# A change to a kernel

A Trainium2 kernel in raw Bass. Each change is traced through the code before it is run; then its result is given, and at the end why.

## The inputs

From the reference program:

~~~python
kernel_name = 'mk_audio_tower_d1_tok_audfeat2048_r4_5f5965'
~~~

The reference program's inputs, by name, type and shape:

~~~text
x: float32 [64, 250, 64]
L0_tok_W: float32 [1024, 512]
L0_tok_b: float32 [512]
L0_tok_g1: float32 [1024]
L0_tok_b1: float32 [1024]
L0_tok_g2: float32 [512]
L0_tok_b2: float32 [512]
L0_attn_Wq: float32 [512, 512]
L0_attn_Wk: float32 [512, 512]
L0_attn_Wv: float32 [512, 512]
L0_attn_Wo: float32 [512, 512]
L0_attn_gamma: float32 [32]
L0_attn_beta: float32 [32]
L0_ffn_gate_w: float32 [64, 512]
L0_ffn_w_gate: float32 [64, 512, 352]
L0_ffn_w_up: float32 [64, 512, 352]
L0_ffn_w_down: float32 [64, 352, 512]
L0_ffn_sw_gate: float32 [512, 704]
L0_ffn_sw_up: float32 [512, 704]
L0_ffn_sw_down: float32 [704, 512]
~~~

## The kernel

This version passes the check below. Parts that the changes do not touch are left out, as marked.

~~~python
from contextlib import ExitStack
import concourse.bass as bass
from concourse import mybir
ALU = mybir.AluOpType
ACT = mybir.ActivationFunctionType
AX = mybir.AxisListType
F32 = mybir.dt.float32
F16 = mybir.dt.float16
U32 = mybir.dt.uint32
P = 128
SEQ = 15
TILE = 8 * SEQ
EPS_TOK, EPS = 1e-6, 1e-5
TOP = 6
CAP = 64
BANK = 512
def build(nc, x, w_tok, b_tok, g1, b1, g2, b2, wq_t, wk_t, wv_t, wo_t, gamma, beta, gate_t,
          w_gate, w_up, w_down, sw_gate, sw_up, sw_down, out):
    TOK, IN = x.shape
    HID = w_tok.shape[1]
    TILES = TOK // TILE
    PAIRS = TILES // 2
    KI, KH = IN // P, HID // P
    D = gamma.shape[0]
    HEADS = HID // D
    E, _, I = w_gate.shape
    IC = [(c * P, min(P, I - c * P)) for c in range(-(-I // P))]
    SI = sw_gate.shape[1]
    ROW = HID + E
    ALL = TOK + CAP
    HALF = PAIRS * TILE
    EPAIRS = E // 2
    ROUND = 4
    ROUNDS = EPAIRS // ROUND
    SPAN = 32
    SH = SI // 2
    HC = [(c * P, min(P, SH - c * P)) for c in range(-(-SH // P))]
    assert ROUNDS == TILES and SH <= BANK
    table = nc.dram_tensor("table", [ALL, ROW], F32).ap()
    ctx = ExitStack()
    with ctx:
        def sb(name, shape, dt=F32):
            return ctx.enter_context(nc.sbuf_tensor(name, shape, dt))
        start = {}
        def sem(name, first=0):
            s = ctx.enter_context(nc.semaphore(name))
            start[name] = first
            return s
        def done(eng, s, n, each=1):
            eng.wait_ge(s, (n + 1) * each + start[s.name])
        def reusable(eng, s, n, depth):
            assert start[s.name] >= depth
            eng.wait_ge(s, n + 1 + start[s.name] - depth)
        def held(eng, s, value, carrier):
            eng.wait_ge(s, value)
            eng.sem_inc(carrier, 1)
        bank = [ctx.enter_context(nc.psum_tensor(f"bank{i}", [P, BANK], F32)) for i in range(8)]
        H = sb("H", [TILE, TILES, HID])
# ... lines 59 to 61 left out
        GU = 2 * KH * I
        WD = 2 * len(IC) * HID
        def ring_slot(t):
            d = t[:, 0:WD].rearrange("p (e c n) -> p e c n", e=2, c=len(IC))
            g = t[:, WD:WD + GU].rearrange("p (e c i) -> p e c i", e=2, c=KH)
            u = t[:, WD + GU:RING].rearrange("p (e c i) -> p e c i", e=2, c=KH)
            return g, u, d
        RING = 2 * GU + WD
        ring0 = sb("ring0", [P, RING])
        WORDS = KI * HID + 4 * KH * HID
        wmem = sb("wmem", [P, WORDS])
        wt = wmem[:, 0:KI * HID].rearrange("p (c n) -> p c n", c=KI)
        def attn_w(i):
            a = KI * HID + i * KH * HID
            return wmem[:, a:a + KH * HID].rearrange("p (c n) -> p c n", c=KH)
        wq, wk, wv, wo = (attn_w(i) for i in range(4))
        assert KH * SI <= KI * HID and KH * SI + 2 * len(HC) * HID <= 3 * KH * HID
        swg = wmem[:, 0:KH * SI].rearrange("p (c n) -> p c n", c=KH)
        swu = wmem[:, KI * HID:KI * HID + KH * SI].rearrange("p (c n) -> p c n", c=KH)
# ... lines 81 to 84 left out
        WORK = 21300
# ... lines 86 to 88 left out
        def carve(part, words):
            a = work_words[part]
            work_words[part] += words
            assert work_words[part] <= WORK - (2 * GU if part == 0 else RING), (part, work_words)
            return work[:, a:a + words]
        oh = carve(0, CAP * E // 2).bitcast(F16).rearrange("p (h s a) -> p h s a", h=2, s=CAP)
        slot_no = carve(0, CAP * EPAIRS // 2).bitcast(F16).rearrange("p (s a) -> p s a", s=CAP)
        listed = carve(0, 2 * BANK)
        b2r = carve(0, HID)
# ... lines 98 to 105 left out
        DENSE_EARLY = work_words[0]
# ... lines 107 to 141 left out
        FAR = 1024.0
        CHOICE_FLOOR = -87.3
        logits_now = sb("logits_now", [TILE, E])
        choice = sb("choice", [TILE, E])
        best = sb("best", [TILE, 8])
        besti = sb("besti", [TILE, 8], U32)
        bestf = sb("bestf", [TILE, 8])
        expert_no = sb("expert_no", [TILE, E])
        equal = sb("equal", [TILE, E, TOP])
        mask = sb("mask", [TILE, E], F16)
        before = sb("before", [TILE, E], F16)
        place = sb("place", [TILE, 2, EPAIRS], F16)
        upper = sb("upper", [TILE, TILE], F16)
        ones_b = sb("ones_b", [TILE, TILE], F16)
        token_no = sb("token_no", [TILE, SPAN], F16)
        own_slot = sb("own_slot", [P, SPAN])
        empty_row = sb("empty_row", [P, 1])
        out_half = sb("out_half", [P, 1])
        rowsum = sb("rowsum", [TILE, TILES])
        token = sb("token", [P, EPAIRS])
        row_f = sb("row_f", [P, EPAIRS])
        row_in = sb("row_in", [P, EPAIRS], U32)
        row_out = sb("row_out", [P, EPAIRS], U32)
        list_in = sb("list_in", [P, ROUND], U32)
        list_out = sb("list_out", [P, ROUND], U32)
        w_now = sb("w_now", [P, ROUND])
        w_tok_in = sem("w_tok_in")
        w_qkv_in = sem("w_qkv_in")
        w_o_in = sem("w_o_in")
        small_in = sem("small_in")
        rows_in = sem("rows_in")
        x_in = sem("x_in")
        carry_p = sem("carry_p")
        carry_v = sem("carry_v")
        consts = sem("consts")
        consts_v = sem("consts_v")
        x_st = sem("x_st"); x_mv = sem("x_mv"); x_sd = sem("x_sd"); x_rs = sem("x_rs")
        x_n = sem("x_n")
        x_tp = sem("x_tp")
        x_ev = sem("x_ev")
        h_mm = sem("h_mm", 1)
        h_add = sem("h_add", 1)
        h_st = sem("h_st"); h_mv = sem("h_mv"); h_sd = sem("h_sd"); h_rs = sem("h_rs")
        h_nm = sem("h_nm"); h_g = sem("h_g"); h_b = sem("h_b")
        a_st = sem("a_st"); a_mv = sem("a_mv"); a_sd = sem("a_sd"); a_rs = sem("a_rs")
        a_ok = sem("a_ok")
        a_tp = sem("a_tp", 1)
        a_ev = sem("a_ev")
        qkv_mm = sem("qkv_mm", 3)
        v_ev = sem("v_ev")
        qk_g = sem("qk_g")
        qk_b = sem("qk_b")
        qk_s = sem("qk_s"); qk_m = sem("qk_m"); qk_c = sem("qk_c")
        qk_sq = sem("qk_sq"); qk_v = sem("qk_v", 1); qk_sd = sem("qk_sd"); qk_r = sem("qk_r")
        qk_ok = sem("qk_ok")
        qk_tp = sem("qk_tp", 2)
        k_ev = sem("k_ev", 2)
        q_ev = sem("q_ev", 2)
        s_mm = sem("s_mm", 4)
        s_sq = sem("s_sq", 4)
        s_ok = sem("s_ok")
        pv_mm = sem("pv_mm", 1)
        z_add = sem("z_add"); z_inv = sem("z_inv")
        o_ok = sem("o_ok", 2)
        o_mm = sem("o_mm", 1)
        r_add = sem("r_add")
        r_st = sem("r_st"); r_mv = sem("r_mv"); r_sd = sem("r_sd"); r_rs = sem("r_rs")
        x2_ok = sem("x2_ok")
        x2_out = sem("x2_out")
        x2_tp = sem("x2_tp", 1)
        x2_ev = sem("x2_ev")
        lg_mm = sem("lg_mm", 1)
        lg_ev = sem("lg_ev", 2)
        x2T_ev = sem("x2T_ev", 2)
        sw_in = sem("sw_in")
        zero_out = sem("zero_out")
        rt = sem("rt")
        place_mm = sem("place_mm")
        idx_mm = sem("idx_mm", 1)
        list_add = sem("list_add", 3)
        rt_exp = sem("rt_exp")
        sc = sem("sc")
        score_out = sem("score_out")
        ls = sem("ls")
        h_out = sem("h_out")
        PIECES = 7
        w_in = [[sem(f"w_in{i}_{k}") for k in range(PIECES)] for i in range(2)]
        xg_in = [sem(f"xg_in{i}") for i in range(ROUND)]
        w_cp = sem("w_cp")
        xg_tp = sem("xg_tp", 2)
        xg_ev = sem("xg_ev", 1)
        g_mm = sem("g_mm", 2)
        u_mm = sem("u_mm", 2)
        silu = sem("silu", 2)
        h_ok = sem("h_ok", 1)
        h_tp = sem("h_tp", 2)
        hT_ev = sem("hT_ev", 1)
        y_mm = sem("y_mm", 2)
        y_ev = sem("y_ev", 1)
        added = sem("added")
        added_all = sem("added_all", 4)
        sx_cp = sem("sx_cp")
        sgu_mm = sem("sgu_mm")
        s_silu = sem("s_silu")
        sh_ok = sem("sh_ok")
        sh_tp = sem("sh_tp", 2)
        shT_ev = sem("shT_ev", 1)
        sy_mm = sem("sy_mm", 1)
        sy_ev = sem("sy_ev", 1)
        s_added = sem("s_added", 1)
        list_cp = sem("list_cp")
        list_out_cp = sem("list_out_cp")
        mem_zero = sem("mem_zero")
        merged = sem("merged")
        def tile_rows(a, t, c):
            return a[bass.ds(t * TILE, TILE), :].rearrange("t (c q) -> t c q", c=c)
        gamma_row = gamma.rearrange("(a d) -> a d", a=1)
        beta_row = beta.rearrange("(a d) -> a d", a=1)
        def piece(sp, i, k, pair):
            g, u, d = wring[i]
            n = I // P
            if k < 4:
                w, src, h = ((g, w_gate), (u, w_up))[k // 2] + (k % 2,)
                to, of = w[:, h], src[bass.ds(2 * pair + h, 1)].rearrange("e (p c) i -> p (e c) i", p=P)
            elif k < 6:
                h = k - 4
                to = d[:, h, 0:n, :]
                of = w_down[bass.ds(2 * pair + h, 1), 0:n * P, :].rearrange("e (c p) n -> p (e c) n", p=P)
            else:
                to = d[0:I - n * P, :, n, :]
                of = w_down[bass.ds(2 * pair, 2), n * P:I, :].rearrange("e p n -> p e n")
            sp.dma_start(to, of).then_inc(w_in[i][k], 16)
        def load_pair(sp, i, pair):
            for k in range(PIECES):
                piece(sp, i, k, pair)
        AHEAD = 3
        def load_pair_again(sp, i, pair, turn_no):
            for k in range(PIECES):
                if k in (0, 2):
                    done(sp, (g_mm, None, u_mm)[k], pair)
                if k == 4:
                    done(sp, y_mm, pair)
                j, before = (i, turn_no + 1) if k >= AHEAD else (1 - i, turn_no + i)
                sp.wait_ge(w_in[j][(k - AHEAD) % PIECES], 16 * before + 16)
                piece(sp, i, k, pair + 2)
        def heads(v):
            return v[0:TILE, :].rearrange("p (h d) -> p h d", d=D)
        def bcast_head(r):
            return r[:, :].unsqueeze(1).to_broadcast([TILE, HEADS, D])
        def per_head(s):
            return s.unsqueeze(2).to_broadcast([TILE, 2 * HEADS, D])
        RT_MASK, RT_PLACE, RT_ONE_HOT, RT_STEPS = 8, 9, 11, 12
        RT_CHOICE = 3
        LISTED = 5
        ZEROED = 16 * (2 + ALL // (2 * P))
        block = ctx.enter_context(nc.Block())
        @block.sync
        def _(sp):
            sp.dma_start(xin[0:TILE], tile_rows(x, 0, KI)).then_inc(x_in, 16)
            sp.dma_start(g1c[:, :], g1).then_inc(small_in, 16)
            sp.dma_start(b1c[:, :], b1).then_inc(small_in, 16)
            for c in (0, KI // 2):
                sp.dma_start(wt[:, c:c + KI // 2, :],
                             w_tok[c * P:(c + KI // 2) * P, :].rearrange("(c p) n -> p c n", p=P))\
                    .then_inc(w_tok_in, 16)
            sp.dma_start(b_row[0:TILE, :], b_tok.to_broadcast([TILE, HID])).then_inc(rows_in, 16)
            sp.dma_start(g2r[0:TILE, :], g2.to_broadcast([TILE, HID])).then_inc(rows_in, 16)
            sp.dma_start(b2r[0:TILE, :], b2.to_broadcast([TILE, HID])).then_inc(rows_in, 16)
            sp.dma_start(gam[:, :], gamma_row.to_broadcast([TILE, D])).then_inc(rows_in, 16)
            sp.dma_start(bet[:, :], beta_row.to_broadcast([TILE, D])).then_inc(rows_in, 16)
            done(sp, x_tp, 0)
            sp.dma_start(xin[0:TILE], tile_rows(x, 1, KI)).then_inc(x_in, 16)
            for w, s in ((wq, wq_t), (wk, wk_t), (wv, wv_t)):
                sp.dma_start(w, s.rearrange("(p c) n -> p c n", p=P)).then_inc(w_qkv_in, 16)
            sp.dma_start(wo, wo_t.rearrange("(c p) n -> p c n", p=P)).then_inc(w_o_in, 16)
            sp.dma_start(gt[:, :, :], gate_t.rearrange("(p c) n -> p c n", p=P)).then_inc(w_o_in, 16)
            load_pair(sp, 0, 0)
            def dense_turn(t, more):
                if more:
                    done(sp, x_tp, t + 1)
                    sp.dma_start(xin[0:TILE], tile_rows(x, t + 2, KI)).then_inc(x_in, 16)
                done(sp, r_add, t)
                sp.dma_start(out[bass.ds(t * TILE, TILE), :].rearrange("t (a n) -> t a n", a=1),
                             H[:, bass.ds(t, 1), :]).then_inc(h_out, 16)
                done(sp, x2_ok, t)
                sp.dma_start(table[bass.ds(t * TILE, TILE), 0:HID].rearrange("t (c q) -> t c q", c=KH),
                             x2[0:TILE]).then_inc(x2_out, 16)
            dense_turn(0, True)
            sp.wait_ge(zero_out, ZEROED)
            for k in range(4):
                piece(sp, 1, k, 1)
            with sp.Fori(1, TILES - 2) as t:
                dense_turn(t, True)
            done(sp, h_mm, TILES - 1)
            sp.dma_start(swg, sw_gate.rearrange("(p c) n -> p c n", p=P)).then_inc(sw_in, 16)
            dense_turn(TILES - 2, False)
            done(sp, qkv_mm, 3 * TILES - 1)
            sp.dma_start(swu, sw_up.rearrange("(p c) n -> p c n", p=P)).then_inc(sw_in, 16)
            for h in range(2):
                a, n, c = h * SH, SH // P, h * len(HC)
                sp.dma_start(swd[:, c:c + n, :], sw_down[a:a + n * P, :].rearrange("(c p) n -> p c n", p=P))\
                    .then_inc(sw_in, 16)
                sp.dma_start(swd[0:SH - n * P, c + n, :], sw_down[a + n * P:a + SH, :]).then_inc(sw_in, 16)
            done(sp, o_mm, TILES - 1)
            for k in range(4, PIECES):
                piece(sp, 1, k, 1)
            dense_turn(TILES - 1, False)
            sp.wait_ge(sc, 3)
            sp.dma_start(table[0:TOK, HID:ROW].rearrange("(t p) e -> p t e", p=TILE), logits[:, :, :])\
                .then_inc(score_out, 16)
            with sp.Fori(0, EPAIRS // 2 - 1) as j:
                for i in range(2):
                    load_pair_again(sp, i, 2 * j + i, j)
            sp.wait_ge(merged, 16)
        @block.gpsimd
        def _(pool):
            def pool_done(s, n):
                held(pool, s, n + 1 + start[s.name], carry_p)
            for s in (added_all, s_added):
                pool.sem_inc(s, start[s.name])
            nc.gpsimd.memset(ident[:, :], 0.0)
            nc.gpsimd.memset(seen[:, :], 1.0)
            nc.gpsimd.memset(upper[:, :], 1.0).then_inc(consts, 1)
            pool.wait_ge(consts, 1)
            nc.gpsimd.affine_select(out=ident[:, :], in_=ident[:, :], compare_op=ALU.not_equal, fill=1.0,
                                    base=0, pattern=[[-1, P]], channel_multiplier=1).then_inc(consts, 1)
            nc.gpsimd.affine_select(out=upper[:, :], in_=upper[:, :], compare_op=ALU.is_gt, fill=0.0,
                                    base=0, pattern=[[1, TILE]], channel_multiplier=-1).then_inc(consts, 1)
            v = seen[:, :].rearrange("k (b i) -> k b i", i=SEQ)
            for n, (pat, base, cm) in enumerate((([[-SEQ, TILE // SEQ], [0, SEQ]], 0, 1),
                                                 ([[SEQ, TILE // SEQ], [0, SEQ]], SEQ - 1, -1),
                                                 ([[SEQ, TILE // SEQ], [1, SEQ]], 0, -1))):
                nc.gpsimd.affine_select(out=v, in_=v, compare_op=ALU.is_ge, fill=0.0, base=base,
                                        pattern=pat, channel_multiplier=cm).then_inc(consts, 1)
                pool.wait_ge(consts, 4 + n)
            nc.gpsimd.iota(expert_no[:, :], pattern=[[1, E]], base=0, channel_multiplier=0,
                           allow_small_or_imprecise_dtypes=True)
            nc.gpsimd.iota(token_no[:, :], pattern=[[0, SPAN]], base=1, channel_multiplier=1,
                           allow_small_or_imprecise_dtypes=True)
            nc.gpsimd.iota(empty_row[:, :], pattern=[[0, 1]], base=TOK + 1, channel_multiplier=1,
                           allow_small_or_imprecise_dtypes=True)
            nc.gpsimd.iota(slot_no[0:TILE], pattern=[[1, CAP], [0, EPAIRS]], base=-int(FAR), channel_multiplier=0,
                           allow_small_or_imprecise_dtypes=True)
            nc.gpsimd.memset(before[:, :], 0.0)
            nc.gpsimd.memset(listed, 0.0)
            nc.gpsimd.memset(qB, 0.0).then_inc(consts, 1)
            pool.wait_ge(rows_in, 80)
            def add_beta(t):
                for b in range(2):
                    pool_done(qk_g, 2 * t + b)
                    half = qk[0:TILE, b * HID:(b + 1) * HID].rearrange("p (h d) -> p h d", d=D)
                    nc.gpsimd.tensor_tensor(half, half, bcast_head(bet), ALU.add).then_inc(qk_b, 1)
            def mask_scores(t):
                for g in range(KH):
                    pool_done(s_sq, t * KH + g)
                    v4 = att[0:TILE, g, :].rearrange("p (j q) -> p j q", j=4)
                    nc.gpsimd.tensor_tensor(v4, v4, seen[:, :].unsqueeze(1).to_broadcast([TILE, 4, TILE]),
                                            ALU.mult).then_inc(s_ok, 1)
            pool.wait_ge(w_o_in, 32)
            nc.gpsimd.memset(zeros, 0.0).then_inc(mem_zero, 1)
            pool.wait_ge(mem_zero, 1)
            pool.dma_start(table[TOK:ALL, :], zeros[0:CAP, 0:ROW]).then_inc(zero_out, 16)
            pool.dma_start(out[TOK:ALL, :], zeros[0:CAP, 0:HID]).then_inc(zero_out, 16)
            for a in range(ALL, 2 * ALL, 2 * P):
                pool.dma_start(out[a:a + 2 * P, :].rearrange("(p r) n -> p (r n)", p=P), zeros).then_inc(zero_out, 16)
            add_beta(0)
            with pool.Fori(0, TILES - 1) as t:
                mask_scores(t)
                add_beta(t + 1)
            mask_scores(TILES - 1)
            def gather(q, pair):
                pool_done(list_cp, pair)
                nc.gpsimd.indirect_dma_start(
                    out=xg[q], out_offset=None, in_=table,
                    in_offset=bass.IndirectOffsetOnAxis(ap=list_in[:, q:q + 1], axis=0),
                    bounds_check=ALL - 1, oob_is_err=True).then_inc(xg_in[q], 16)
            def gather_again(q, pair):
                pool_done(xg_tp, pair - ROUND)
                pool_done(w_cp, pair - ROUND)
                gather(q, pair)
            def add_shared(t, pairs):
                pool_done(sy_ev, t)
                pool.dma_start(out[bass.ds(t * TILE, TILE), :], s_y[0:TILE, :], accum_op=ALU.add).then_inc(added, 16)
                held(pool, added, 16 * (pairs + t) + 16, carry_p)
                pool.sem_inc(s_added, 1)
            def expert_turn(q, pair, r, more):
                shared = q == ROUND - 1 and (not isinstance(pair, int) or r + 1 < TILES)
                if shared:
                    add_shared(r + 1, pair)
                tiles = r + 1 + shared
                pool_done(y_ev, pair)
                pool_done(list_out_cp, pair)
                nc.gpsimd.indirect_dma_start(
                    out=out, out_offset=bass.IndirectOffsetOnAxis(ap=list_out[:, q:q + 1], axis=0),
                    in_=ys[q], in_offset=None, bounds_check=2 * ALL - 1, oob_is_err=True,
                    compute_op=ALU.add).then_inc(added, 16)
                if more:
                    gather_again((q + 1) % ROUND, pair + ROUND + 1)
                held(pool, added, 16 * (pair + tiles) + 16, carry_p)
                pool.sem_inc(added_all, 1)
            pool.wait_ge(x2_out, 16 * TILES)
            pool.wait_ge(score_out, 16)
            pool.wait_ge(zero_out, ZEROED)
            for q in range(ROUND):
                gather(q, q)
            gather_again(0, ROUND)
            pool.wait_ge(h_out, 16 * TILES)
            add_shared(0, 0)
            with pool.Fori(0, ROUNDS - 2) as r:
                for q in range(ROUND):
                    expert_turn(q, ROUND * r + q, r, True)
            for pair in range(EPAIRS - 2 * ROUND, EPAIRS):
                expert_turn(pair % ROUND, pair, pair // ROUND, pair + ROUND + 1 < EPAIRS)
            pool.dma_start(out[0:TOK, :].rearrange("(p r) n -> p (r n)", p=TOK // 8),
                           out[ALL:ALL + TOK, :].rearrange("(p r) n -> p (r n)", p=TOK // 8),
                           accum_op=ALU.add, max_dma_last_dim=4 * HID).then_inc(merged, 16)
            pool.wait_ge(merged, 16)
        @block.scalar
        def _(act_):
            for s in (k_ev, s_sq, lg_ev, x2T_ev, silu, xg_ev, y_ev, shT_ev, sy_ev):
                act_.sem_inc(s, start[s.name])
            def by_chunk(b, n=KH):
                return b[:, 0:n * TILE].rearrange("p (c q) -> p c q", c=n)
            def root(k, before, after, t, e):
                done(act_, before, t)
                nc.scalar.activation(sd[:, k:k + 1], mv[:, k, 1:2], ACT.Sqrt, bias=e[0:TILE, 0:1])\
                    .then_inc(after, 1)
            def patches_turned(t):
                done(act_, x_tp, t)
                reusable(act_, h_mm, t, 1)
                for c in range(KI):
                    ins = nc.scalar.activation(xT[:, c, :], by_chunk(bank[4 + c // 4])[:, c % 4, :], ACT.Identity,
                                               bias=b1c[:, c:c + 1], scale=g1c[:, c:c + 1])
                ins.then_inc(x_ev, 1)
            def a_turned(t):
                done(act_, a_tp, t)
                reusable(act_, qkv_mm, 3 * t + 2, 3)
                nc.scalar.copy(aT, by_chunk(bank[3])).then_inc(a_ev, 1)
            def v_taken(t):
                done(act_, qkv_mm, 3 * t + 2)
                if not isinstance(t, int) or t:
                    done(act_, pv_mm, t - 1)
                nc.scalar.copy(vv[0:TILE, :], bank[6][0:TILE, :]).then_inc(v_ev, 1)
            def qk_squared(t):
                done(act_, qk_c, t)
                reusable(act_, qk_v, t, 1)
                nc.scalar.activation(sq[0:TILE, :], qk[0:TILE, :], ACT.Square).then_inc(qk_sq, 1)
            def qk_root(t):
                done(act_, qk_v, t)
                nc.scalar.activation(hsd[:, :], hvar[:, :], ACT.Sqrt, bias=eps[0:TILE, 0:1], scale=1.0 / D)\
                    .then_inc(qk_sd, 1)
            def k_turned(t):
                done(act_, qk_tp, 2 * t)
                reusable(act_, s_mm, 4 * t + 3, 4)
                for b in range(2, 4):
                    nc.scalar.copy(qB[D * b:D * b + D, :, b, :], by_chunk(bank[0])[D * b:D * b + D])
                done(act_, qk_tp, 2 * t + 1)
                nc.scalar.copy(kT, by_chunk(bank[1])).then_inc(k_ev, 1)
            def scores_squared(t, groups):
                for g in groups:
                    done(act_, s_mm, t * KH + g)
                    nc.scalar.activation(att[0:TILE, g, :], bank[4 + g % 3][0:TILE, 0:4 * TILE],
                                         ACT.Square, scale=float(D) ** -0.5).then_inc(s_sq, 1)
            def x2_turned(t):
                done(act_, x2_tp, t)
                reusable(act_, lg_mm, t, 1)
                nc.scalar.copy(x2_now, by_chunk(bank[3])).then_inc(x2_ev, 1)
            def x2_kept(t):
                nc.scalar.copy(X2T[:, :, bass.ds(t * TILE, TILE)], by_chunk(bank[3])).then_inc(x2T_ev, 1)
            def logits_taken(t):
                done(act_, lg_mm, t)
                nc.scalar.copy(logits_now[:, :], bank[3][0:TILE, 0:E]).then_inc(lg_ev, 1)
            def dense_turn(t, first=False, last=False, more=True):
                k_turned(t)
                if not first:
                    x2_turned(t - 1)
                    x2_kept(t - 1)
                scores_squared(t, (0,))
                if not last:
                    root(1, h_mv, h_sd, t + 1, eps_tok)
                scores_squared(t, (1, 2, 3))
                if not first:
                    logits_taken(t - 1)
                if not last:
                    root(2, a_mv, a_sd, t + 1, eps)
                    a_turned(t + 1)
                if more:
                    root(0, x_mv, x_sd, t + 2, eps_tok)
                if not last:
                    v_taken(t + 1)
                if more:
                    patches_turned(t + 2)
                if not last:
                    qk_squared(t + 1)
                    qk_root(t + 1)
# ... lines 537 to 549 left out
            dense_turn(0, first=True)
            with act_.Fori(1, TILES - 2) as t:
                dense_turn(t)
            dense_turn(TILES - 2, more=False)
            dense_turn(TILES - 1, last=True, more=False)
            x2_turned(TILES - 1)
            x2_kept(TILES - 1)
# ... lines 557 to 559 left out
            def turned(q, pair):
                done(act_, xg_tp, pair)
                reusable(act_, u_mm, pair, 2)
                nc.scalar.copy(xgT[q % 2], bank[2][:, :].rearrange("p (c q) -> p c q", c=KH)).then_inc(xg_ev, 1)
            def gated(q, pair):
                done(act_, g_mm, pair)
                reusable(act_, h_tp, pair, 2)
                nc.scalar.activation(act[q % 2], bank[0][:, 0:I], ACT.Silu).then_inc(silu, 1)
            def result(q, pair):
                done(act_, y_mm, pair)
                reusable(act_, added_all, pair, ROUND)
                nc.scalar.copy(ys[q], bank[4][:, :]).then_inc(y_ev, 1)
            def s_gated(t, h):
                done(act_, sgu_mm, 2 * t + h)
                reusable(act_, sh_tp, 2 * t + h, 2)
                nc.scalar.activation(s_a[0:TILE, h, :], bank[5][0:TILE, 0:SH], ACT.Silu).then_inc(s_silu, 1)
            def s_turned(t, h):
                done(act_, sh_tp, 2 * t + h)
                reusable(act_, sy_mm, t, 1)
                full = SH // P
                c = h * len(HC)
                nc.scalar.copy(s_hT[:, c:c + full, :],
                               bank[7][:, 0:full * TILE].rearrange("p (c q) -> p c q", q=TILE))
                nc.scalar.copy(s_hT[0:SH - full * P, c + full, :],
                               bank[7][0:SH - full * P, full * TILE:(full + 1) * TILE]).then_inc(shT_ev, 1)
            def s_result(t):
                done(act_, sy_mm, t)
                reusable(act_, s_added, t, 1)
                nc.scalar.copy(s_y[0:TILE, :], bank[5][0:TILE, :]).then_inc(sy_ev, 1)
            def expert_turn(q, p, r):
                if not isinstance(p, int) or p + 1 < EPAIRS:
                    gated(q + 1, p + 1)
                if q == ROUND - 1 and (not isinstance(p, int) or r + 1 < TILES):
                    s_result(r + 1)
                if not isinstance(p, int) or p + 2 < EPAIRS:
                    turned(q + 2, p + 2)
                result(q, p)
                if isinstance(p, int) and r + 1 >= TILES:
                    return
                if q == 0:
                    s_gated(r + 1, 0)
                elif q == 1:
                    s_turned(r + 1, 0)
                    s_gated(r + 1, 1)
                elif q == 2:
                    s_turned(r + 1, 1)
            s_gated(0, 0)
# ... lines 607 to 612 left out
            s_result(0)
            with act_.Fori(0, ROUNDS - 1) as r:
                for q in range(ROUND):
                    expert_turn(q, ROUND * r + q, r)
            for q in range(ROUND):
                expert_turn(q, EPAIRS - ROUND + q, ROUNDS - 1)
        @block.vector
        def _(v):
# ... lines 621 to 626 left out
            def patch_stats(t):
                held(v, x_in, 16 * t + 16, carry_v)
                for b in range(2):
                    ins = nc.vector.bn_stats(st_x[:, b, :], xin[0:TILE, b * KI // 2:(b + 1) * KI // 2, :]
                                             .rearrange("p c q -> p (c q)"))
                ins.then_inc(x_st, 1)
                held(v, x_st, t + 1, carry_v)
                nc.vector.bn_aggr(mv[:, 0, :], st_x[:, :, :].rearrange("p a b -> p (a b)")).then_inc(x_mv, 1)
            def norm_stats(k, t, s_in, s_st, s_mv):
                held(v, s_in, t + 1 + start[s_in.name], carry_v)
                nc.vector.bn_stats(st_h[:, k - 1, :], H[:, bass.ds(t, 1), :].rearrange("p a n -> p (a n)"))\
                    .then_inc(s_st, 1)
                held(v, s_st, t + 1, carry_v)
                nc.vector.bn_aggr(mv[:, k, :], st_h[:, k - 1, :]).then_inc(s_mv, 1)
            def inverse(k, t, s_sd, s_rs):
                done(v, s_sd, t)
                nc.vector.reciprocal(rs[:, k:k + 1], sd[:, k:k + 1]).then_inc(s_rs, 1)
                done(v, s_rs, t)
            def normed(k, to, of):
                return nc.vector.tensor_scalar(to, of, mv[:, k, 0:1], rs[:, k:k + 1], ALU.subtract, ALU.mult)
            def patch_norm(t):
                inverse(0, t, x_sd, x_rs)
                normed(0, xin[0:TILE], xin[0:TILE]).then_inc(x_n, 1)
            def chunks(view):
                return view.rearrange("p a (q c) -> p (a c) q", c=KH)
            def token_row(t):
                done(v, h_mm, t)
                row = H[:, bass.ds(t, 1), :]
                nc.vector.tensor_tensor(row, bank[2][0:TILE, :].unsqueeze(1), b_row[0:TILE, :].unsqueeze(1),
                                        ALU.add).then_inc(h_add, 1)
# ... lines 657 to 669 left out
            def q_turned(t):
                done(v, qk_tp, 2 * t)
                reusable(v, s_mm, 4 * t + 3, 4)
                for b in range(2):
                    ins = nc.vector.tensor_copy(qB[D * b:D * b + D, :, b, :],
                                                bank[0][D * b:D * b + D, 0:4 * TILE].rearrange("p (g q) -> p g q", g=KH))
                ins.then_inc(q_ev, 1)
            def divided(t):
                done(v, pv_mm, t)
                reusable(v, o_ok, t, 1)
                nc.vector.tensor_scalar(zi, bank[2][:, 0:4 * TILE], EPS, None, ALU.add).then_inc(z_add, 1)
                done(v, z_add, t)
                nc.vector.reciprocal(zi, zi).then_inc(z_inv, 1)
                done(v, z_inv, t)
                reusable(v, o_mm, t, 1)
                nc.vector.tensor_tensor(oT.rearrange("p c q -> p (c q)"), bank[7][:, 0:4 * TILE], zi, ALU.mult)\
                    .then_inc(o_ok, 1)
            def by_gamma(t, b):
                done(v, qkv_mm, 3 * t + b)
                reusable(v, qk_tp, 2 * t + b, 2)
                nc.vector.tensor_tensor(
                    qk[0:TILE, b * HID:(b + 1) * HID].rearrange("p (h d) -> p h d", d=D),
                    bank[4 + b][0:TILE, :].rearrange("p (h d) -> p h d", d=D),
                    gam[:, :].unsqueeze(1).to_broadcast([TILE, HEADS, D]), ALU.mult).then_inc(qk_g, 1)
            def qk_centred(t):
                done(v, qk_b, 2 * t + 1)
                nc.vector.tensor_reduce(hsum[:, :], heads(qk), AX.X, ALU.add).then_inc(qk_s, 1)
                done(v, qk_s, t)
                nc.vector.tensor_scalar(hsum[:, :], hsum[:, :], 1.0 / D, None, ALU.mult).then_inc(qk_m, 1)
                done(v, qk_m, t)
                nc.vector.tensor_tensor(heads(qk), heads(qk), per_head(hsum[:, :]), ALU.subtract).then_inc(qk_c, 1)
            def qk_variance(t):
                done(v, qk_sq, t)
                nc.vector.tensor_reduce(hvar[:, :], heads(sq), AX.X, ALU.add).then_inc(qk_v, 1)
            def qk_scaled(t):
                done(v, qk_sd, t)
                nc.vector.reciprocal(hsd[:, :], hsd[:, :]).then_inc(qk_r, 1)
                done(v, qk_r, t)
                nc.vector.tensor_tensor(heads(qk), heads(qk), per_head(hsd[:, :]), ALU.mult).then_inc(qk_ok, 1)
            def residual(t):
                done(v, o_mm, t)
                row = H[:, bass.ds(t, 1), :]
                nc.vector.tensor_tensor(row, bank[3][0:TILE, :].unsqueeze(1), row, ALU.add).then_inc(r_add, 1)
                norm_stats(3, t, r_add, r_st, r_mv)
            def x2_norm(t):
                inverse(3, t, r_sd, r_rs)
                reusable(v, x2_tp, t, 1)
                if not isinstance(t, int) or t:
                    v.wait_ge(x2_out, 16 * t)
                normed(3, x2[0:TILE], chunks(H[:, bass.ds(t, 1), :])).then_inc(x2_ok, 1)
            def routed(t, n):
                return RT_STEPS * t + n
            def route_mask(t):
# ... lines 723 to 725 left out
                nc.vector.tensor_scalar(logits[:, bass.ds(t, 1), :], logits_now[:, :].unsqueeze(1), best[:, 0:1],
                                        None, ALU.subtract).then_inc(rt, 1)
                nc.vector.tensor_scalar(choice[:, :], logits_now[:, :], best[:, 0:1], CHOICE_FLOOR,
                                        ALU.subtract, ALU.max).then_inc(rt, 1)
# ... lines 730 to 741 left out
            def route_place(t):
                done(v, place_mm, t)
                nc.vector.scalar_tensor_tensor(place[:, :, :].rearrange("p h a -> p a h"),
                                               mask[:, :].rearrange("p (a h) -> p a h", h=2), -FAR,
                                               bank[7][0:TILE, 0:E].rearrange("p (a h) -> p a h", h=2),
                                               ALU.mult, ALU.add).then_inc(rt, 1)
                nc.vector.tensor_tensor(before[:, :], before[:, :], mask[:, :], ALU.add).then_inc(rt, 1)
                v.wait_ge(rt, routed(t, RT_PLACE))
                reusable(v, idx_mm, t, 1)
                for h in range(2):
                    ins = nc.vector.tensor_tensor(oh[0:TILE, h], slot_no[0:TILE],
                                                  place[:, h:h + 1, :].to_broadcast([TILE, CAP, EPAIRS]), ALU.is_equal)
                ins.then_inc(rt, 1)
            def route_list(t):
                done(v, idx_mm, t)
                for b in range(2):
                    part = listed[:, b * BANK:(b + 1) * BANK]
                    ins = nc.vector.tensor_tensor(part, part, bank[b][:, :], ALU.add)
                ins.then_inc(list_add, 1)
                nc.vector.tensor_scalar(token_no[:, :], token_no[:, :], float(TILE), None, ALU.add).then_inc(rt, 1)
            def columns(t):
                done(v, s_mm, TILES * KH - 1)
                nc.vector.tensor_copy(s_x, X2T[:, :, bass.ds(t * TILE, TILE)]).then_inc(sx_cp, 1)
            def s_gated(t, h):
                done(v, s_silu, 2 * t + h)
                nc.vector.tensor_tensor(s_a[0:TILE, h, :], s_a[0:TILE, h, :], bank[6][0:TILE, 0:SH], ALU.mult)\
                    .then_inc(sh_ok, 1)
            def dense_turn(t, first=False, last=False, more=True):
                q_turned(t)
                if not last:
                    token_row(t + 1)
                    token_norm(t + 1)
                if not first:
                    route_mask(t - 1)
                if last:
                    columns(0)
                divided(t)
                if more:
                    patch_stats(t + 2)
                if not last:
                    by_gamma(t + 1, 0)
                if more:
                    patch_norm(t + 2)
                if not last:
                    by_gamma(t + 1, 1)
                if not first:
                    route_place(t - 1)
                if not last:
                    qk_centred(t + 1)
                if not last:
                    qk_variance(t + 1)
                residual(t)
                if not last:
                    qk_scaled(t + 1)
                x2_norm(t)
# ... lines 797 to 814 left out
            v.wait_ge(consts, 7)
            nc.vector.tensor_scalar(empty_row[CAP:P, :], empty_row[CAP:P, :], float(-CAP), None, ALU.add)
            dense_turn(0, first=True)
            with v.Fori(1, TILES - 2) as t:
                dense_turn(t)
            dense_turn(TILES - 2, more=False)
            dense_turn(TILES - 1, last=True, more=False)
            by_tile = [TILE, TILES, E]
            route_mask(TILES - 1)
# ... lines 824 to 833 left out
            done(v, list_add, TILES - 1)
            mine = listed.rearrange("p (s a) -> p s a", a=EPAIRS)
            nc.vector.tensor_tensor(mine, mine, own_slot[:, :].unsqueeze(2).to_broadcast([P, SPAN, EPAIRS]), ALU.mult)\
                .then_inc(ls, 1)
            v.wait_ge(ls, 1)
# ... lines 839 to 844 left out
            v.wait_ge(ls, 4)
            nc.vector.tensor_scalar(row_in[:, :], row_f[:, :], -1.0, None, ALU.add)
            nc.vector.tensor_scalar(row_out[:, :], row_f[:, :], out_half[:, 0:1], None, ALU.add).then_inc(ls, 1)
            v.wait_ge(ls, LISTED)
            def take_list(q, pair):
                nc.vector.tensor_copy(list_in[:, q:q + 1], row_in[:, bass.ds(pair, 1)]).then_inc(list_cp, 1)
            def gated(q, pair, r, more):
# ... lines 852 to 860 left out
                done(v, silu, pair)
                done(v, u_mm, pair)
                done(v, w_cp, pair)
                nc.vector.scalar_tensor_tensor(act[i], act[i], w_now[:, q:q + 1], bank[1][:, 0:I],
                                               ALU.mult, ALU.mult).then_inc(h_ok, 1)
            def turned(q, pair):
                i = q % 2
                done(v, h_tp, pair)
                reusable(v, y_mm, pair, 2)
                full = I // P
                nc.vector.tensor_copy(hT[i][:, 0:full, :], bank[3][:, 0:full * P].rearrange("p (c q) -> p c q", c=full))
                nc.vector.tensor_copy(hT[i][0:I - full * P, full, :], bank[3][0:I - full * P, full * P:(full + 1) * P])\
                    .then_inc(hT_ev, 1)
                reusable(v, added_all, pair, ROUND)
                nc.vector.tensor_copy(list_out[:, q:q + 1], row_out[:, bass.ds(pair, 1)]).then_inc(list_out_cp, 1)
            def expert_turn(q, p, r):
                looped = not isinstance(p, int)
                turned(q, p)
                if looped or p + 1 < EPAIRS:
                    gated((q + 1) % ROUND, p + 1, r + (q + 1) // ROUND, looped or p + 1 + ROUND < EPAIRS)
                if q < 2 and (looped or r + 1 < TILES):
                    s_gated(r + 1, q)
                if q == 1 and (looped or r + 2 < TILES):
                    columns(r + 2)
            for q in range(ROUND):
# ... lines 886 to 888 left out
            gated(0, 0, 0, True)
            with v.Fori(0, ROUNDS - 2) as r:
                for q in range(ROUND):
                    expert_turn(q, ROUND * r + q, r)
            for p in range(EPAIRS - 2 * ROUND, EPAIRS):
                expert_turn(p % ROUND, p, p // ROUND)
        @block.tensor
        def _(pe):
            for s in (h_mm, a_tp, qkv_mm, qk_tp, s_mm, pv_mm, o_mm, x2_tp, lg_mm, idx_mm, xg_tp,
                      g_mm, u_mm, h_tp, y_mm, sh_tp, sy_mm):
                pe.sem_inc(s, start[s.name])
            id_t = ident[0:TILE, 0:TILE]
            def turned(b, of, n=KH):
                for c in range(n):
                    ins = pe.transpose(b[:, c * TILE:(c + 1) * TILE], of[0:TILE, c, :], id_t)
                return ins
            def product(b, of, w, n=KH, cols=HID):
                for c in range(n):
                    ins = pe.matmul(b[0:TILE, 0:cols], of[:, c, :], w[:, c, :], start=(c == 0), stop=(c == n - 1))
                return ins
            def patches(t):
                done(pe, x_n, t)
                for b in range(2):
                    if not isinstance(t, int) or t >= 2:
                        done(pe, qk_g, 2 * (t - 1) + b)
                    ins = turned(bank[4 + b], xin[:, 4 * b:4 * b + 4])
                ins.then_inc(x_tp, 1)
            def tokens(t, chunks=(0, KI)):
                if chunks[0] == 0:
                    done(pe, x_ev, t)
                    reusable(pe, h_add, t, 1)
                    if not isinstance(t, int) or t >= 2:
                        done(pe, o_ok, t - 2)
                for c in range(*chunks):
                    ins = pe.matmul(bank[2][0:TILE, :], xT[:, c, :], wt[:, c, :], start=(c == 0), stop=(c == KI - 1),
                                    skip_group_check=True)
                if chunks[1] == KI:
                    ins.then_inc(h_mm, 1)
            def a_columns(t):
                done(pe, a_ok, t)
                reusable(pe, lg_ev, t, 2)
                turned(bank[3], a_n).then_inc(a_tp, 1)
            def routed(t, n):
                return RT_STEPS * t + n
            def queue_places(t):
                pe.wait_ge(rt, routed(t, RT_MASK))
                if not isinstance(t, int) or t + 1 < TILES:
                    done(pe, o_ok, t + 1)
                pe.matmul(bank[7][0:TILE, 0:E], upper[:, :], mask[:, :], start=True, stop=False)
                pe.matmul(bank[7][0:TILE, 0:E], ones_b[:, :], before[:, :], start=False, stop=True)\
                    .then_inc(place_mm, 1)
            def slot_lists(t):
                pe.wait_ge(rt, routed(t, RT_ONE_HOT))
                for b in range(2):
                    for g in range(P // SPAN):
                        first = SPAN * (g % 2) + SPAN // 2 * b
                        ins = pe.matmul(bank[b][SPAN * g:SPAN * g + SPAN, :], token_no[:, :],
                                        oh[0:TILE, g // 2, first:first + SPAN // 2, :].rearrange("p s a -> p (s a)"),
                                        start=True, stop=True, skip_group_check=True, tile_position=(0, SPAN * g))
                ins.then_inc(idx_mm, 1)
            def qkv(t, route=None):
                done(pe, a_ev, t)
                reusable(pe, s_sq, t * KH + 3, 4)
                for b, w in enumerate((wq, wk, wv)):
                    product(bank[4 + b], aT, w).then_inc(qkv_mm, 1)
                    if b == 1 and route is not None:
                        queue_places(route)
            def qk_columns(t):
                done(pe, qk_ok, t)
                if not isinstance(t, int) or t >= 2:
                    done(pe, list_add, t - 2)
                turned(bank[0], qk[:, 0:HID].rearrange("p (c q) -> p c q", c=KH)).then_inc(qk_tp, 1)
                turned(bank[1], qk[:, HID:2 * HID].rearrange("p (c q) -> p c q", c=KH)).then_inc(qk_tp, 1)
            def scores(t):
                done(pe, q_ev, t)
                done(pe, k_ev, t)
                done(pe, v_ev, t)
                for g in range(KH):
                    if g == 3:
                        done(pe, s_sq, t * KH)
                    pe.matmul(bank[4 + g % 3][0:TILE, 0:4 * TILE], kT[:, g, :],
                              qB[:, g, :, :].rearrange("p j q -> p (j q)"), start=True, stop=True)\
                        .then_inc(s_mm, 1)
            def heads_sums(t, last):
                reusable(pe, o_ok, t, 1)
                if not last:
                    done(pe, h_add, t + 1)
                for g in range(KH):
                    if g == KH - 1 and not last:
                        a_columns(t + 1)
                    done(pe, s_ok, t * KH + g)
# ... lines 980 to 988 left out
                ins.then_inc(pv_mm, 1)
            def attention_out(t, last):
                done(pe, o_ok, t)
                if last:
                    done(pe, lg_ev, t - 1)
                product(bank[3], oT, wo).then_inc(o_mm, 1)
            def x2_columns(t):
                done(pe, x2_ok, t)
                turned(bank[3], x2).then_inc(x2_tp, 1)
            def gate_logits(t):
                done(pe, x2_ev, t)
                done(pe, x2T_ev, t)
                product(bank[3], x2_now, gt, cols=E).then_inc(lg_mm, 1)
            def s_gate_up(t, h):
                if h == 0:
                    done(pe, sx_cp, t)
                    reusable(pe, sy_ev, t, 1)
                else:
                    done(pe, sh_ok, 2 * t)
                for b, w in ((5, swg), (6, swu)):
                    for c in range(KH):
                        ins = pe.matmul(bank[b][0:TILE, 0:SH], s_x[:, c, :], w[:, c, h * SH:(h + 1) * SH],
                                        start=(c == 0), stop=(c == KH - 1))
                ins.then_inc(sgu_mm, 1)
            def s_inner(t, h):
                done(pe, sh_ok, 2 * t + h)
                reusable(pe, shT_ev, 2 * t + h, 1)
                for c, (a, w) in enumerate(HC):
                    ins = pe.transpose(bank[7][0:w, c * TILE:(c + 1) * TILE], s_a[0:TILE, h, a:a + w], id_t)
                ins.then_inc(sh_tp, 1)
            def s_down(t, h):
                done(pe, shT_ev, 2 * t + h)
                for c, (a, w) in enumerate(HC):
                    k = h * len(HC) + c
                    ins = pe.matmul(bank[5][0:TILE, :], s_hT[0:w, k, :], swd[0:w, k, :],
                                    start=(k == 0), stop=(k == 2 * len(HC) - 1))
                if h:
                    ins.then_inc(sy_mm, 1)
            def dense_turn(t, first=False, last=False, more=True):
                if not first and not last:
                    tokens(t + 1, (0, KI - 1))
                qk_columns(t)
                if not first and not last:
                    tokens(t + 1, (KI - 1, KI))
                if not first:
                    x2_columns(t - 1)
                scores(t)
                if not first:
                    gate_logits(t - 1)
                heads_sums(t, last)
                if not last:
                    qkv(t + 1, None if first else t - 1)
                    if more:
                        patches(t + 2)
                    attention_out(t, last)
                    if not first:
                        slot_lists(t - 1)
                else:
                    done(pe, s_sq, TILES * KH - 1)
                    pe.wait_ge(sw_in, 96)
                    s_gate_up(0, 0)
                    attention_out(t, last)
                    queue_places(t - 1)
                    slot_lists(t - 1)
# ... lines 1053 to 1063 left out
            dense_turn(0, first=True)
            with pe.Fori(1, TILES - 2) as t:
                dense_turn(t)
            dense_turn(TILES - 2, more=False)
            dense_turn(TILES - 1, last=True)
            x2_columns(TILES - 1)
            gate_logits(TILES - 1)
            queue_places(TILES - 1)
            slot_lists(TILES - 1)
            def rows(q, pair, r):
                pe.wait_ge(xg_in[q], 16 * r + 16)
                reusable(pe, xg_ev, pair, 1)
                for c in range(KH):
                    ins = pe.transpose(bank[2][:, c * P:(c + 1) * P], xg[q][:, c * P:(c + 1) * P], ident[:, :])
                ins.then_inc(xg_tp, 1)
            def gate_up(q, pair, turn_no):
                i = q % 2
                done(pe, xg_ev, pair)
                reusable(pe, h_ok, pair, 1)
                for b, w, s in ((0, wring[i][0], g_mm), (1, wring[i][1], u_mm)):
                    for h in range(2):
                        pe.wait_ge(w_in[i][2 * b + h], 16 * turn_no + 16)
                    for c in range(KH):
                        for h in range(2):
                            ins = pe.matmul(bank[b][CAP * h:CAP * h + CAP, 0:I], xgT[i][:, c, CAP * h:CAP * h + CAP],
                                            w[:, h, c, :], start=(c == 0), stop=(c == KH - 1))
                    ins.then_inc(s, 1)
            def inner(q, pair):
                done(pe, h_ok, pair)
                reusable(pe, hT_ev, pair, 1)
                for c, (a, w) in enumerate(IC):
                    ins = pe.transpose(bank[3][0:w, c * P:(c + 1) * P], act[q % 2][:, a:a + w], ident[:, :])
                ins.then_inc(h_tp, 1)
            def down(q, pair, turn_no):
                i = q % 2
                for k in range(4, PIECES):
                    pe.wait_ge(w_in[i][k], 16 * turn_no + 16)
                done(pe, hT_ev, pair)
                reusable(pe, y_ev, pair, 1)
                for c, (a, w) in enumerate(IC):
                    for h in range(2):
                        ins = pe.matmul(bank[4][CAP * h:CAP * h + CAP, :], hT[i][0:w, c, CAP * h:CAP * h + CAP],
                                        wring[i][2][0:w, h, c, :], start=(c == 0), stop=(c == len(IC) - 1))
                ins.then_inc(y_mm, 1)
            def expert_turn(q, p, r):
                looped = not isinstance(p, int)
                if looped or p + 1 < EPAIRS:
                    gate_up(q + 1, p + 1, 2 * r + (q + 1) // 2)
                if q == ROUND - 1 and (looped or r + 1 < TILES):
                    s_down(r + 1, 1)
                inner(q, p)
                if looped or p + 2 < EPAIRS:
                    rows((q + 2) % ROUND, p + 2, r + (q + 2) // ROUND)
                down(q, p, 2 * r + q // 2)
                if q == ROUND - 1:
                    pass
                elif looped or r + 1 < TILES:
                    if q == 0:
                        s_gate_up(r + 1, 0)
                    elif q == 1:
                        s_inner(r + 1, 0)
                        s_gate_up(r + 1, 1)
                    else:
                        s_inner(r + 1, 1)
                        s_down(r + 1, 0)
# ... lines 1129 to 1136 left out
            s_down(0, 1)
            with pe.Fori(0, ROUNDS - 1) as r:
                for q in range(ROUND):
                    expert_turn(q, ROUND * r + q, r)
            for q in range(ROUND):
                expert_turn(q, EPAIRS - ROUND + q, ROUNDS - 1)
_INS = ['x', 'w_tok', 'b_tok', 'g1', 'b1', 'g2', 'b2', 'wq_t', 'wk_t', 'wv_t', 'wo_t', 'gamma', 'beta', 'gate_t',
        'w_gate', 'w_up', 'w_down', 'sw_gate', 'sw_up', 'sw_down']
def layout(inputs):
    import numpy as np
    a = {k: np.asarray(v) for k, v in inputs.items()}
    x = a['x']
# ... lines 1149 to 1162 left out
def kernel(**inputs):
    import concourse.bacc as _bacc
    from concourse import mybir as _mybir
    from concourse.bass_utils import run_bass_kernel_spmd as _run
    arrays, (batch, n) = layout(inputs)
    nc = _bacc.Bacc("TRN2", target_bir_lowering=False, num_devices=1)
    args = [nc.dram_tensor(f"in_{k}", arrays[k].shape, _mybir.dt.from_np(arrays[k].dtype), kind="ExternalInput").ap()
            for k in _INS]
    hid = arrays['w_tok'].shape[1]
    out = nc.dram_tensor("out_0", (2 * (batch * n + CAP), hid), _mybir.dt.float32, kind="ExternalOutput").ap()
# ... lines 1173 to 1176 left out
~~~

## The check

Each version is built for the chip and then run in the instruction-level simulator with its race detector on. The run must end, and the outputs must be finite and agree with the reference within bounds. A version can fail by a data race, a semaphore race, a deadlock, NaN or inf, wrong values, a read of memory that it has not written, or a refusal by the build. The simulator fills memory that was never written with NaN and refuses most reads of bytes that still belong to an earlier tile. The race detector takes semaphore waits and drains, with what follows from them, as order. Queue order serves between TensorE's matmuls and transposes, except in the row-tile case below; on another engine it does not order a compute instruction's write after an earlier compute instruction's read, whatever the distance. It also counts as data races, when nothing orders them, two engines on one PSUM bank and 32-partition quadrant, reads included; two matmuls from different row tiles of one tiling mode into one bank and quadrant; and two Pool instructions in which different Q7 cores both read or both write the same 16 partitions, the cores being counted from each operand's start partition. A wait on an engine's compute instruction covers its earlier compute instructions. Most reads of SBUF or PSUM bytes last written under another tensor's name are refused, padding included.

## Change 1, to the kernel above

~~~diff
--- before.py
+++ after.py
@@ -275,15 +275,18 @@
             for k in range(PIECES):
                 piece(sp, i, k, pair)
         AHEAD = 3
-        def load_pair_again(sp, i, pair, turn_no):
-            for k in range(PIECES):
-                if k in (0, 2):
-                    done(sp, (g_mm, None, u_mm)[k], pair)
-                if k == 4:
-                    done(sp, y_mm, pair)
-                j, before = (i, turn_no + 1) if k >= AHEAD else (1 - i, turn_no + i)
-                sp.wait_ge(w_in[j][(k - AHEAD) % PIECES], 16 * before + 16)
-                piece(sp, i, k, pair + 2)
+        def load_again(sp, slot, pieces, pair, turn_no):
+            for k in pieces:
+                if k in (0, 2, 4):
+                    done(sp, (g_mm, None, u_mm, None, y_mm)[k], pair - 2)
+                if k < AHEAD:
+                    sp.wait_ge(w_in[slot][PIECES - AHEAD + k], 16 * turn_no)
+                elif isinstance(pair, int) and pair == EPAIRS - 1 and k >= 4:
+                    sp.wait_ge(w_in[1 - slot][k], 16 * turn_no + 16)
+                else:
+                    j, n = (slot, turn_no) if k < 4 else (1 - slot, turn_no + slot)
+                    sp.wait_ge(w_in[j][k - AHEAD], 16 * n + 16)
+                piece(sp, slot, k, pair)
         def heads(v):
             return v[0:TILE, :].rearrange("p (h d) -> p h d", d=D)
         def bcast_head(r):
@@ -349,9 +352,17 @@
             sp.wait_ge(sc, 3)
             sp.dma_start(table[0:TOK, HID:ROW].rearrange("(t p) e -> p t e", p=TILE), logits[:, :, :])\
                 .then_inc(score_out, 16)
-            with sp.Fori(0, EPAIRS // 2 - 1) as j:
-                for i in range(2):
-                    load_pair_again(sp, i, 2 * j + i, j)
+            gate_and_up, down = range(0, 4), range(4, PIECES)
+            load_again(sp, 0, gate_and_up, 2, 1)
+            with sp.Fori(0, EPAIRS // 2 - 2) as j:
+                load_again(sp, 1, gate_and_up, 2 * j + 3, j + 1)
+                load_again(sp, 0, down, 2 * j + 2, j + 1)
+                load_again(sp, 0, gate_and_up, 2 * j + 4, j + 2)
+                load_again(sp, 1, down, 2 * j + 3, j + 1)
+            last = EPAIRS // 2 - 1
+            load_again(sp, 1, gate_and_up, EPAIRS - 1, last)
+            load_again(sp, 0, down, EPAIRS - 2, last)
+            load_again(sp, 1, down, EPAIRS - 1, last)
             sp.wait_ge(merged, 16)
         @block.gpsimd
         def _(pool):
~~~

### Trace

1. Hunks.
 - Hunk 1 replaces `load_pair_again` with `load_again(sp, slot, pieces, pair, turn_no)`. It touches ring slots `wring[0]` and `wring[1]`, semaphores `w_in[i][k]`, and waits on `g_mm`, `u_mm`, `y_mm`. `pair` now names the pair being loaded, so the released pair is `pair - 2`.
 - Hunk 2 replaces the single loop over whole pairs with a schedule that separates pieces 0-3 (gate, up) from 4-6 (down): one load before the loop, four inside, three after. It adds local names `gate_and_up`, `down` and `last`.

2. Sizes. `listed` has `2 * BANK` = 1024 words and is viewed as `SPAN` = 32 by `EPAIRS`, so EPAIRS = 32, E = 64. `ROUNDS == TILES` gives 8. The loop `Fori(0, EPAIRS // 2 - 2)` runs j = 0..13 and `last` = 15. The end is exclusive: the old loop to 15 with `pair + 2` reached 2*14+1+2 = 31, the last pair.

3. Coverage. Is each piece of pairs 2..31 loaded once?
 - Slot 0 gate/up: pair 2 before the loop, then 2j+4 = 4..30.
 - Slot 1 gate/up: 2j+3 = 3..29, then 31.
 - Slot 0 down: 2j+2 = 2..28, then 30.
 - Slot 1 down: 2j+3 = 3..29, then 31.
 Nothing is missing or doubled. The highest expert index in the loop is 2*30+1 = 61, below 64. The slot is always the parity of the pair.

4. Turn numbers. Pair p lands as load number p//2 in its slot, so its semaphores end at 16*(p//2)+16. The calls pass 1 for pair 2, j+1 for 2j+3 and 2j+2, j+2 for 2j+4, and 15 for 30 and 31. All equal p//2. PE's `gate_up(q + 1, p + 1, 2 * r + (q + 1) // 2)` and `down(q, p, 2 * r + q // 2)` expect the same numbers, as ROUND is 4.

5. Overwrite of weights still being read. Lines: `if k in (0, 2, 4): done(sp, (g_mm, None, u_mm, None, y_mm)[k], pair - 2)`.
 - For pair 2 at k=0: pair-2 = 0 and `g_mm` starts at 2, so the wait is for 3, met only by the gate matmuls of pair 0. Piece 1 follows the same wait on the queue.
 - k=2 waits `u_mm`, and piece 3 follows it.
 - k=4 waits `y_mm`, and pieces 5 and 6 follow it.
 - For pair 17 (j=7): the wait is for pair 15, the previous holder of slot 1.
 - For pair 31: pair 29.
 The increment sits on the last matmul of each group. The Trainium skill's tensor-engine page says that matmuls complete in program order, so the earlier ones of the group have finished reading too. Splitting the pieces keeps each region's own release.

6. Does gate/up of pair 3 now arrive too early, ahead of `y_mm` of pair 0? Its destination is the gate and up part of slot 1, last read by pair 1's gate and up. `ring_slot` puts `d` in `t[:, 0:WD]` and gate/up above it, so slot 1's down weights for pair 1 lie elsewhere. The early start overwrites nothing live.

7. The landing waits for k < 3: `sp.wait_ge(w_in[slot][PIECES - AHEAD + k], 16 * turn_no)`, that is, pieces 4, 5, 6 of pair-2.
 - Pair 2, turn 1: `w_in[0][4..6]` >= 16, issued by `load_pair(sp, 0, 0)`.
 - Pair 3, turn 1: `w_in[1][4..6]` >= 16, issued after `done(sp, o_mm, TILES - 1)`.
 - Pair 4 (j=0), turn 2: >= 32, from down of pair 2, issued two calls before.
 - Pair 5 (j=1), turn 2: >= 32, from down of pair 3 at the end of j=0.
 - Pair 31, turn 15: >= 240, from pair 29 at j=13, load number 14.
 Each named increment has been issued, so none waits for a later instruction of its own queue.

8. The other landing waits.
 - k = 3 waits `w_in[slot][0]` >= 16*turn+16, the piece 0 issued three pieces earlier in the same call.
 - Down of 2j+2 (slot 0) waits `w_in[1][1..3]` >= 16*(j+1)+16: gate/up of 2j+3, issued in the call before.
 - Down of 2j+3 (slot 1) uses n = j+1+1: `w_in[0][1..3]` >= 16*(j+2)+16: gate/up of 2j+4, the call before.
 - Down of 30 waits `w_in[1][1..3]` >= 256: gate/up of 31, the call before.
 - Down of 31 would have needed slot 0 load 16, which does not exist. The branch `pair == EPAIRS - 1 and k >= 4` waits `w_in[0][k]` >= 256 instead, pieces of pair 30 just issued. In loop calls `pair` is not an int, so that branch is skipped as intended.

9. Can two transfers share a semaphore in flight? The next increment of `w_in[slot][k]` comes with pair p after SP has waited on p-2's matmuls. PE waited for `w_in[i][2 * b + h]` on both halves before `g_mm` or `u_mm`, and for 4, 5 and 6 before `y_mm`. So the previous 16 had fully landed and PE's wait had passed before the new DMA starts. The skill's DMA page warns that a shared semaphore in flight may be filled by the later transfer; here one transfer at a time uses each. SP's own waits in steps 7 and 8 precede the following increment of that semaphore on SP's queue, so no later increment can meet them.

10. Deadlock between SP and PE. PE's order is gu(p+1), inner(p), rows(p+2), down(p): gu0, gu1, d0, gu2, d1, gu3, d2, gu4, d3, gu5.
 SP's order is GU2 (needs gu0), GU3 (gu1), D2 (d0), GU4 (gu2), D3 (d1), GU5 (gu3), D4 (d2), GU6 (gu4).
 - PE's gu2 needs GU2, which needs only gu0.
 - gu3 needs GU3, issued after gu1.
 - d2 needs D2, after d0.
 - gu4 needs GU4, which waits gu2 and sits behind D2; both predecessors precede gu4 on PE.
 - d3 needs D3, which waits d1, before d3.
 In general GU(p) waits gu(p-2) and D(p) waits d(p-2), and everything ahead of them on SP waits on PE work earlier still.
 At the tail, GU31 waits gu29, D30 waits d28, D31 waits d29. All precede gu31, d30 and d31. `score_out` is issued before the first of these waits, so Pool's gather, which PE's rows need, is not held up.

11. Build matters. `wait_ge` with an expression of j was already used in the old loop (`16 * before + 16`), as was `bass.ds(2 * pair + h, 1)`. The loop still holds 14 DMAs. The old caller is gone with its helper; `wring`, `piece` and `done` exist. The local `down` is in the sync function only, apart from PE's. No operand shape changes.

12. Weighing. Omitted parts of dense_turn, gated and the PE prologue, which should hold `gate_up(0, ...)`, hold unseen lines; the shown pieces leave their relation to SP unchanged. The riskiest new access is gate/up of pair 2j+3 written before down of 2j+2. It is closed by `done(sp, (g_mm, None, u_mm, None, y_mm)[k], pair - 2)`. No fault was found on any traced trip, so the forecast is a pass.

Verdict before the run: it passes the check (chance of passing: 93 in 100).

### Result

The version passed the check.

## Why change 1 passed

A near version deadlocked:

~~~text
DeadlockException: Deadlock detected!
simulate(): machine quiescent with 5 timeline(s) still parked — deadlock:
  The program has branches, so an instruction said to be still to come may never run.
  Core 0: SP is stuck at I-284 (DMACopy, kernel.py:273): w_in0_1 (Sem180) is 256 and must be >= 272. Everything found on this core that adds to it has run; SP I-244 (DMACopy, kernel.py:273) is the last in program order.
  Core 0: PL is stuck at I-680 (EventSemaphore, just before kernel.py:443): y_ev (Sem207) is 32 and must be >= 33. ACT I-1092 (TensorCopy, kernel.py:580) would add 1, but comes 1 instruction after I-1091, where ACT is stuck.
[cut]
~~~

From that version to this one:

~~~diff
--- before.py
+++ after.py
@@ -282,4 +282,6 @@
                 if k < AHEAD:
                     sp.wait_ge(w_in[slot][PIECES - AHEAD + k], 16 * turn_no)
+                elif isinstance(pair, int) and pair == EPAIRS - 1 and k >= 4:
+                    sp.wait_ge(w_in[1 - slot][k], 16 * turn_no + 16)
                 else:
                     j, n = (slot, turn_no) if k < 4 else (1 - slot, turn_no + slot)
~~~

The easiest place to break is the last load, `load_again(sp, 1, down, EPAIRS - 1, last)`. In the steady order of the loop each piece waits for the landing of a piece issued `AHEAD` = 3 positions earlier. For slot 1's down pieces the general rule is `(1 - slot, turn_no + slot)`, which means slot 0's next load.

For pair 31, `turn_no` is 15, so n = 16 and the first wait is `w_in[0][1]` >= 16*16+16 = 272. Slot 0 carries only the even pairs 0..30. That is 16 loads, so its semaphore ends at 256.

The near version, without the two added lines, stops exactly there: `w_in0_1` "is 256 and must be >= 272", with every increment already run. `y_ev` at 32 with 33 needed fits pair 31 never getting its down product; that chain through ACT is likely, since the message names only the stuck points.

The line `elif isinstance(pair, int) and pair == EPAIRS - 1 and k >= 4:` sends this call to `w_in[1 - slot][k]` >= 256, met by pieces 4 to 6 of pair 30, issued one call earlier.

The deciding rule comes from the code and the message: a wait needs a value that the issued increments reach. Weight reuse stays covered by the `g_mm`, `u_mm` and `y_mm` waits on `pair - 2`.

On a chip. No chip run of this version is shown, and a pass in the simulator leaves that open.

The trace in hindsight. The forecast was right. Step 8 decided it: it found that down of pair 31 would need a slot 0 load that does not exist and closed it with the added branch, the very spot where the near version hung at 256 against 272.

Step 7 has one false detail: for pair 4 it says the down load of pair 2 was "issued two calls before". In the loop the order is pair 3 gate/up, pair 2 down, pair 4 gate/up, so it is one call before. The wait of 32 stands.

The pass settles, in the simulator, the doubts of steps 9 and 10 on shared semaphores and on SP against PE. Step 12 named the left-out PE prologue; step 10 assumes that gu0, the head of its PE order, stands there.

To carry over. When a prefetch loop throttles itself by waiting on a later load in the other slot, compute the final calls' targets and compare them with the total that slot's loads ever add.
